# A change to a kernel

A Trainium2 kernel in raw Bass. Each change is traced through the code before it is run; then its result is given, and at the end why.

## The kernel

This version passes the check below. Parts that the changes do not touch are left out, as marked.

~~~python
from contextlib import ExitStack
import concourse.bass as bass
from concourse import mybir
F32 = mybir.dt.float32
F32R = mybir.dt.float32r
BF16 = mybir.dt.bfloat16
I32 = mybir.dt.int32
U32 = mybir.dt.uint32
ALU = mybir.AluOpType
ACT = mybir.ActivationFunctionType
AX = mybir.AxisListType
P = 128
HEADS = 16
# ... lines 14 to 21 left out
TOPK = 4
NV = 5
def decoder_layer(nc, x, fside, ctxw, Wqkv, bqkv, Wo, bo, gate_w, ebias, w1, w2, w3, sw1, sw2, sw3, out):
    B, S, D = x.shape
    C = D // P
    ST = S // P
    I2 = ctxw.shape[2]
    C2 = I2 // P
    E, _, F = w1.shape
    NT = B * ST
    T = B * S
    KF = [(k * P, min(P, F - k * P)) for k in range((F + P - 1) // P)]
    SH = sw1.shape[1] // F
    SCALE = float(HD) ** -0.5
    PW = ST * S - P * ST * (ST - 1) // 2
    RT = (TOPK * T + (P - 1) * E) // P
    RT += RT % 2
    assert D == 512 and S == 512 and HEADS * HD == D and I2 == 256 and sw1.shape[1] == SH * F
    x2_d = nc.dram_tensor("x2_d", [T, D], F32).ap()
    sx_d = nc.dram_tensor("sx_d", [T + P, D], F32).ap()
    with ExitStack() as ctx:
        def sb(name, shape, dt=F32, stack=ctx):
            return stack.enter_context(nc.sbuf_tensor(name, shape, dt))
        def sem(name):
# ... lines 46 to 51 stand in the diff
        sel = sb("sel", [P, C, P])
        tri16 = sb("tri16", [P, E, E])
        tri4 = sb("tri4", [P, 4, 4])
        upper = sb("upper", [P, P])
        k128 = sb("k128", [P, E, NT])
        jrow = sb("jrow", [P, P, 1])
# ... lines 58 to 62 left out
        score = sb("score", [P, NT, E])
        rank = sb("rank", [P, NT, E])
        chosen = sb("chosen", [P, NT, E])
        cwk = sb("cwk", [P, NT, TOPK])
        UPN, DNN = C * F, len(KF) * D
        WN = 2 * UPN + DNN
        room = sb("room", [P, max(2 * WN, 4 * C * D + D)])
        assert WN <= 3 * C * D
# ... lines 71 to 75 left out
        psR = [ctx.enter_context(nc.psum_tensor(f"psR{i}", [P, 512], F32)) for i in range(NR)]
        psA = ctx.enter_context(ExitStack())
        psST = psA.enter_context(nc.psum_tensor("psST", [P, 3 * 512], F32))
# ... lines 79 to 86 left out
        s_wlast = sem("s_wlast")
# ... lines 88 to 101 left out
        s_exp = sem("s_exp")
# ... lines 103 to 114 left out
        s_x2st = sem("s_x2st")
        MERGED = 8
        def quant_steps(n, cn):
            return ([("wtr", n, c) for c in range(cn)] + [("xtr", n, c) for c in range(cn)] + [("s", n)]
                    + [("ws", n), ("wq", n), ("wb", n)] + [("wqt", n, c) for c in range(cn)]
                    + [("xs", n), ("xq", n)] + [("xqt", n, c) for c in range(cn)] + [("h", n, i) for i in range(ST)])
        def quad(j):
            return (j + 2) % 4
# ... lines 123 to 129 stand in the diff
            return (kind, *(int(n) for n in ns))
        SEQ = [step(word) for word in (
            "xt:0 xt:1 xt:2 ln1 xt:3 wtr:0:0 qk:0 v:0 wtr:0:1 wtr:0:2 wtr:0:3 xtr:0:0 xtr:0:1 xtr:0:2 xtr:0:3 s:0 qk:1 "
            "v:1 ws:0 qk:2 wq:0 qk:3 wb:0 v:2 max:0 max:1 wqt:0:0 wqt:0:1 max:2 wqt:0:2 wqt:0:3 max:3 xs:0 qk:4 rows:0 "
# ... lines 134 to 152 stand in the diff
            def __init__(self, steps, start):
                self.steps, self.start, self.where, self.holder = steps, start, {}, []
                n = [0, 0, 0, 0]
                for x in steps:
                    self.where[x] = tuple(n)
                    used = TICKS.get(x[0], 0)
# ... lines 159 to 165 left out
        class At:
            def __init__(self, p, turn):
                self.p, self.turn = p, turn
            def value(self, which, local):
                p = self.p
                if self.turn is None:
# ... lines 172 to 179 left out
            def let_go(self, eng, x, more=0):
                if x[0] in BY_ACT:
                    eng.wait_ge(s_afree, self.value(2, self.p.where[x][2] + more + 1))
                else:
                    eng.wait_ge(s_dfree, self.value(1, self.p.where[x][1] + more + 1))
            def bank(self, x, more=0):
                return psR[(self.p.where[x][0] + more) % NR][:, :]
            def take_bank(self, pe, x, more=0):
                n = self.p.where[x][0] + more
                if n >= NR:
                    self.let_go(pe, *self.p.holder[n - NR])
                elif n == 0 and self.p.start[0]:
                    pe.wait_ge(s_dfree, self.value(1, 0))
                    apart(pe)
                    pe.wait_ge(s_afree, self.value(2, 0))
                return self.bank(x, more)
        A_ONLY = [x for x in SEQ if x[0] not in B_KINDS]
# ... lines 197 to 209 stand in the diff
        def passes(eng, walk):
            walk(first_pass.steps, 0, None, At(first_pass, None))
            with eng.Fori(1, B) as i:
                walk(both_pass.steps, i, i - 1, At(both_pass, i - 1))
            walk(last_pass.steps, None, B - 1, At(last_pass, None))
# ... lines 215 to 222 left out
        xs = sb("xs", [P, ST, D])
        xq = sb("xq", [P, ST, D], BF16)
        xqT = sb("xqT", [P, C, S], BF16)
        wqT = sb("wqT", [P, C, S], BF16)
        wsc_bc = sb("wsc_bc", [P, D])
        x2T = xs
        small = sb("small", [P, 16])
        biased = sb("biased", [P, ST, E])
        gmax = sb("gmax", [P, ST, 4])
        gpair = sb("gpair", [P, ST * 16])
        gpair2 = sb("gpair2", [P, ST * 16])
        grank = sb("grank", [P, ST, 4])
        cwt = sb("cwt", [P, ST, E])
        wsum = sb("wsum", [P, ST])
        epair = xs[:, 0:2, :].rearrange("p a n -> p (a n)")
        epair2 = xs[:, 2:4, :].rearrange("p a n -> p (a n)")
# ... lines 239 to 254 left out
        xT = sa("xT", [P, C, S])
        v_s = sa("v_s", [P, ST, D])
        qhl = sa("qhl", [P, 2, 2, S], F32R)
        qst = sa("qst", [P, 2, 4, S], F32R)
        kst = sa("kst", [P, 2, 4, S], F32R)
        pT = sa("pT", [P, 4, PW])
        nm = sa("nm", [P, HEADS, ST])
        nmh = sa("nmh", [4 * ST, 2, P], F32R)
        nml = sa("nml", [4 * ST, 2, P], F32R)
        rden = sa("rden", [P, S])
        otu = sa("otu", [P, C, S])
        scr_d = nc.dram_tensor("scr_d", [2 * C, 2, P, S], F32).ap()
# ... lines 267 to 271 left out
        KOFF = [0, S, 2 * S, 2 * S - P]
        def mid(t, k):
            return t.rearrange("p a (o b) -> p a o b", o=1).to_broadcast([P, t.shape[1], k, t.shape[2]])
        def last(t, k):
            return t.rearrange("p a (b o) -> p a b o", o=1).to_broadcast([P, t.shape[1], t.shape[2], k])
        def front(t, n):
            return t.rearrange("p (o a) b -> p o a b", o=1).to_broadcast([P, n, t.shape[1], t.shape[2]])
        def as4(t, n, a, b):
            return t[:, 0:n * a * b].rearrange("p (n a b) -> p n a b", a=a, b=b)
        def bias_row(b, lo):
            return b[lo:lo + D].rearrange("(a n) -> a n", a=1).to_broadcast([P, D])
        s_w = sem("s_w")
        s_slotld = sem("s_slotld")
        sw1_v = sw1.rearrange("(c p) (s f) -> p s c f", p=P, f=F)
        sw3_v = sw3.rearrange("(c p) (s f) -> p s c f", p=P, f=F)
# ... lines 287 to 300 left out
        silg = se("silg", [P, F])
        hg = se("hg", [P, F])
# ... lines 303 to 312 left out
        FG = 2
        WK = NT * TOPK * E
        wa, wb_ = work[:, 0:WK], work[:, WK:2 * WK]
        assert 2 * WK <= 2 * ST * D
# ... lines 317 to 322 left out
        assert OWN + OHA <= ST * D and ST * D + OHB <= 2 * ST * D + ST * I2 + ST * D
# ... lines 324 to 346 left out
        w1_s, w3_s = (sb(n, [P, 2, 2, C, F], F32R, stW) for n in ("w1_s", "w3_s"))
# ... lines 348 to 354 left out
        psTX, psUA, psUB, psTH, psY0 = (
            psE.enter_context(nc.psum_tensor(n, [P, 512], F32)) for n in ("psTX", "psUA", "psUB", "psTH", "psY0"))
        psP, psQ, psY1 = psR
        psY = [psY0, psY1]
# ... lines 359 to 375 left out
        s_up = sem("s_up")
        s_sil = sem("s_sil")
# ... lines 378 to 460 left out
        def _(sp):
# ... lines 462 to 473 left out
            def shared_expert(s):
                rows = sw2[s * F:(s + 1) * F, :]
# ... lines 476 to 491 left out
            def between(n, s):
                if (n, s) == (MERGED, 0):
                    sp.wait_ge(s_x2st, 16 * B)
# ... lines 495 to 502 left out
            sp.dma_start(bo_bc[:, :], bias_row(bo, 0)).then_inc(s_wlast, 16)
            sp.dma_start(wo_s[:, :, :], Wo.rearrange("(c p) n -> p c n", p=P)).then_inc(s_wlast, 16)
            sp.dma_start(ebias_bc[:, :], ebias.rearrange("(a n) -> a n", a=1).to_broadcast([P, E])).then_inc(s_wlast, 16)
            def walk(steps, a, b, at):
# ... lines 507 to 518 left out
                for x in steps:
# ... lines 520 to 524 left out
                    elif x[0] == "qk" and x[1] % 2:
# ... lines 526 to 532 left out
                        if g >= 2:
                            sp.wait_ge(s_st, a * (2 * HEADS) + 8 * (g - 1))
# ... lines 535 to 544 left out
                    elif x == ("ready",):
                        attention_over(sp)
                        sp.wait_ge(s_x2st, 16 * (B - 1))
# ... lines 548 to 554 left out
                    elif x[0] == "ln2":
                        sp.wait_ge(s_x2, b + 1)
                        apart(sp)
                        sp.dma_start(x2_v[:, bass.ds(b, 1)], x1[:, :, :]).then_inc(s_x2st, 16)
# ... lines 559 to 566 left out
            for g in range(NT // FG):
                rows = slice(FG * g, FG * (g + 1))
                sp.dma_start(fin[:, rows, :], sx_v[:, rows]).then_inc(s_cin[g], 16)
            for g in range(NT // FG):
                rows = slice(FG * g, FG * (g + 1))
                sp.wait_ge(s_cy, FG * (g + 1))
                sp.dma_start(o_v[:, rows], fin[:, rows, :]).then_inc(s_out, 16)
            sp.wait_ge(s_out, 16 * (NT // FG))
        @block.gpsimd
        def _(pool):
            n = [0]
            def fill(t, v):
# ... lines 579 to 617 left out
            def walk(steps, a, b, at):
                for x in steps:
# ... lines 620 to 623 left out
                    elif x[0] == "scores":
                        h = x[1]
                        for m, blocks in enumerate((((0, 1),), ((S, 1), (2 * S - P, 2)))):
                            pool.wait_ge(s_exp, a * (2 * HEADS) + 2 * h + m + 1)
# ... lines 628 to 632 left out
                        if 6 <= h < 6 + ST:
                            i = h - 6
                            if i == 0:
                                if b is None:
                                    pool.wait_ge(s_wlast, 48)
# ... lines 638 to 674 left out
            for g in range(NT // FG):
                rows = slice(FG * g, FG * (g + 1))
                pool.wait_ge(s_cv, g + 1)
                pool.tensor_tensor(rs2[:, rows], ve[:, rows], halfn[:, 0:FG], ALU.pow).then_inc(s_cp, 1)
        @block.scalar
        def _(act):
            def split(e, buf, which):
                act.wait_ge(s_w, e * 64 + 64)
                apart(act)
                for n in which:
                    raw, hi, lo = parts(buf)[n]
                    act.copy(hi, raw).then_inc(s_whi, 1)
# ... lines 687 to 689 left out
            def gate(h):
                act.wait_ge(s_up, h + 1)
                act.activation(silg[:, :], psUA[:, 0:F], ACT.Silu).then_inc(s_sil, 1)
            def half(kind, n, s, par):
                if kind == "ha":
                    if is_last(n, NT) and s == SH - 1:
                        act.wait_ge(s_up, NH - 1)
                        split(SH, 0, UP)
# ... lines 698 to 703 left out
                if is_last(n, NT) and s == SH - 1:
                    act.wait_ge(s_dn, NH - 1)
                    split(SH, 0, DOWN)
            def one(j, par, facts):
                if_first(act, facts, split, UP)
# ... lines 709 to 716 left out
                if_first(act, facts, split, DOWN)
# ... lines 718 to 726 left out
            def walk(steps, a, b, at):
                for x in steps:
                    if x[0] in BY_ACT:
                        act.wait_ge(s_rfull, at.ticket(x) + 1)
                        t, c = at.bank(x), x[-1]
                        if x[0] == "xt":
                            act.copy(xT[:, c, :], t).then_inc(s_afree, 1)
                        elif x[0] in ("wqt", "xqt"):
                            act.copy((wqT if x[0] == "wqt" else xqT)[:, c, :], t.bitcast(BF16)[:, 0:S]).then_inc(s_afree, 1)
                        elif x[0] == "x2t":
                            act.copy(x2T[:, c, :], t).then_inc(s_afree, 1)
                        elif x[0] == "lg":
                            act.copy(lgT[:, :], t[0:E, :]).then_inc(s_afree, 1)
                        else:
                            act.activation(score[:, bass.ds(b * ST, ST), :].rearrange("p n e -> p (n e)"), t[:, 0:ST * E],
                                           ACT.Sigmoid).then_inc(s_afree, 1)
                    elif x[0] == "qk":
                        n = x[1]
                        m = n // 2 + C * (n % 2)
                        act.wait_ge(s_rfull, at.ticket(x) + 1)
                        if n >= 2:
                            act.wait_ge(s_scr, a * (32 * C) + 32 * (n // 2))
                        act.activation(qhl[:, n % 2, 0, :], at.bank(x), ACT.Identity,
                                       bias=bqk[:, m:m + 1]).then_inc(s_qkhi, 1)
                    elif x[0] == "scores":
                        h = x[1]
                        if h >= 4:
                            act.wait_ge(s_pv, a * (HEADS // 2) + h // 2 - 1)
                            apart(act)
                        for m, (lo, hi) in enumerate(((0, S), (S, PW))):
                            act.wait_ge(s_st, a * (2 * HEADS) + 2 * h + m + 1)
                            act.activation(pT[:, h % 4, lo:hi], psST[:, lo:hi], ACT.Exp, scale=SCALE).then_inc(s_exp, 1)
                    elif x[0] == "weigh" and x[1] % 4 == 3:
                        act.wait_ge(s_pv, a * (HEADS // 2) + x[1] // 2 + 1)
# ... lines 761 to 763 left out
                    elif x[0] == "split":
                        split(x[1], x[1], UP + DOWN)
                    elif x == ("lead",):
                        high_x(0, 0)
                    elif x[0] in ("ha", "hb"):
                        half(*x, x[1] % 2)
                    elif x[0] == "a2":
                        at.let_go(act, ("h", 0, ST - 1))
# ... lines 772 to 780 left out
        def _(pe):
            SPLIT = [(0, 0), (1, 0), (0, 1)]
            def counts():
                pe.wait_ge(s_dve, last_pass.end()[3])
                pe.wait_ge(s_afree, last_pass.end()[2])
                pe.matmul(psP[:, 0:NE], upper[:, :], chosen[:, :, :].rearrange("p n e -> p (n e)"), start=True, stop=True)
                pe.matmul(psQ[:, 0:NE], ones[:, :], chosen[:, :, :].rearrange("p n e -> p (n e)"), start=True,
# ... lines 788 to 798 left out
            def up(par, buf):
                for t, w in ((psUA, w1_s), (psUB, w3_s)):
                    for c in range(C):
                        for n, (a_, b_) in enumerate(SPLIT):
                            mm = pe.matmul(t[:, 0:F], xgT[:, par, a_, c * P:(c + 1) * P], w[:, buf, b_, c, :],
# ... lines 804 to 824 left out
            def half(kind, n, s, par):
                if kind == "ha":
                    if s == 0:
                        pe.wait_ge(s_xe, n + 1)
                    if n == 0:
                        pe.wait_ge(s_wlo, 2 * (s + 1))
                    if not (is_first(n) and s == 0):
                        pe.wait_ge(s_hm, SH * n + s)
                    up(par, s)
                    return
# ... lines 835 to 840 stand in the diff
                elif not is_first(n):
                    down_shared(n - 1, SH - 1, 1 - par)
                turned(SH * n + s)
            def between(n, s):
                if (n, s) == (MERGED, 1):
                    counts()
                for m in FILLS.get((n, 0) if s else (n - 1, 1), []):
# ... lines 848 to 857 left out
            def down_routed(j, par, regs):
                pe.wait_ge(s_ht, j + (NH + 1))
                pe.wait_ge(s_ye, NT if is_first(j) else j + (NT - 1))
                apart(pe)
                pe.wait_ge(s_w2lo, regs[0])
                down(psY[par], bass.ds(regs[1], 1))
            def one(j, par, state):
# ... lines 865 to 868 left out
                if not is_last(j, RT):
                    gathered(j + 1, 1 - par)
                if is_first(j):
                    down_shared(NT - 1, SH - 1, 1 - par)
                after = registers(j + 1) if j + 1 < RT else None
                if not is_first(j):
# ... lines 875 to 880 stand in the diff
                return mm
            pe.wait_ge(s_const, 15)
            pe.wait_ge(s_wfirst, 32)
            for c in range(C):
                mm = pe.transpose(psOT[:, c * E:(c + 1) * E], gw[:, c * P:(c + 1) * P], ident[0:E, 0:E])
            mm.then_inc(s_gw, 1)
            pe.wait_ge(s_gwT, 3)
            def walk(steps, a, b, at):
# ... lines 889 to 892 left out
                group = {}
                for x in steps:
                    if x == ("ready",):
                        pe.wait_ge(s_zero, 1)
                    elif x == ("lead",):
                        loaded(0)
# ... lines 899 to 904 stand in the diff
                    if b is None and x in (("qk", 0), ("v", 0), ("wo", 0)):
                        pe.wait_ge(*{"qk": (s_wqk, 32), "v": (s_wv, 32), "wo": (s_wlast, 48)}[kind])
                    if x == ("xt", 0):
                        pe.wait_ge(s_x, 16 * (a + 1))
                    elif x in (("qk", 0), ("h", 0, 0), ("h", 1, 0), ("wo", 0), ("lg",), ("lgt",)):
                        at.let_go(pe, {"qk": ("xt", C - 1), "h": ("xqt", n, (C2 if n else C) - 1), "wo": ("bc", C - 1),
                                       "lg": ("x2t", C - 1), "lgt": ("lg",)}[kind])
                        apart(pe)
                    elif x == ("wtr", 0, 0):
                        pe.wait_ge(s_bw, 32 * b + 32)
                    elif kind == "xtr" and c == 0:
                        pe.wait_ge(s_qin, 2 * b + n + 1)
                    elif kind in ("ws", "wb"):
                        pe.wait_ge(s_diag, 4 * b + 2 * n + 1 + (kind == "wb"))
                    elif kind in ("wqt", "xqt") and c == 0:
                        pe.wait_ge(s_quant, 4 * b + 2 * n + 1 + (kind == "xqt"))
                    elif x == ("x2t", 0):
# ... lines 922 to 924 left out
                    elif kind == "scores" and n % 4 == 0:
                        pe.wait_ge(s_mrow[n // 4 % 2], 32 * (2 * a + n // 8 + 1))
                    elif x == ("bc", 0):
                        pe.wait_ge(s_rden, a + 1)
                    elif kind == "rows":
                        at.let_go(pe, ("max", 4 * n + 3), ST - 1)
                        apart(pe)
                    if kind in ONE:
                        t = at.take_bank(pe, x)
                    if kind in ("rows", "lgt"):
                        apart(pe)
# ... lines 936 to 942 left out
                    elif kind == "max":
                        i, j = n // 4 % 2, n % 4
                        for q in range(ST):
                            t = at.take_bank(pe, x, q)
# ... lines 947 to 949 left out
                            pe.matmul(t[:, q * P:(q + 1) * P], identb[:, :], mask_qk[:, :], start=False,
                                      stop=True).then_inc(s_rfull, 1)
                    elif kind == "rows":
                        mm = pe.transpose(t[0:4 * ST, 0:P], nm[:, 4 * n:4 * n + 4, :].rearrange("p h q -> p (h q)"),
                                          ident[:, :])
                    elif kind == "scores":
                        i, j = n // 4 % 2, n % 4
                        for kb in (0, 3, 1, 2):
                            if n and kb in (0, 3):
                                pe.wait_ge(s_exp, a * (2 * HEADS) + 2 * n - (kb == 0))
                            o, w = (KOFF[kb], S - kb * P) if kb < 3 else (KOFF[3] - P, 2 * P)
                            mm = pe.matmul(psST[:, o:o + w], kst[0:98, i, j, kb * P:(kb + 1) * P], qst[0:98, i, j, S - w:S],
# ... lines 962 to 964 left out
                    elif kind == "weigh":
                        p_, part = divmod(n, 2)
                        g, two = divmod(p_, 2)
                        pe.wait_ge(s_sel, a * (3 * HEADS) + 6 * p_ + (6 if part else 4))
                        if n % 4 == 0 and g:
                            pe.wait_ge(s_ot, a * C + g)
                        if n == 0:
                            at.let_go(pe, ("v", ST - 1))
                        pair = [(2 * p_ + m, 2 * two + m) for m in range(2)]
                        for kb in ((1, 2, 3) if part else (0,)):
                            cols = slice(KOFF[kb], KOFF[kb] + S - kb * P)
                            for h, j in pair:
                                pe.matmul(psOT[HD * j:HD * (j + 1), kb * P:S], v_s[:, kb, h * HD:(h + 1) * HD],
                                          pT[:, h % 4, cols], start=(kb == 0), stop=(kb == ST - 1), skip_group_check=True)
                            for h, j in pair:
                                q0 = HD * quad(j)
                                mm = pe.matmul(psDEN[q0:q0 + HD, kb * P:S], hot[:, g, :], pT[:, h % 4, cols],
# ... lines 982 to 985 left out
                    elif kind == "bc":
                        mm = product(t, [(sel[:, n, :], rden[:, :])])
                    elif kind == "wo":
                        mm = product(t, [(otu[:, k, n * P:(n + 1) * P], wo_s[:, k, :]) for k in range(C)])
                    elif kind == "wtr":
                        mm = transposes(t, wc if n else wf, c)
                    elif kind == "xtr":
                        mm = transposes(t, h1 if n else x1, c)
                    elif kind in ("ws", "xs"):
                        w = I2 if n else D
                        mm = product(t[:, 0:w], [(ones[:, :], dg[:, int(kind == "xs"), 0:w])])
                    elif kind == "wb":
                        mm = product(t, [(ones[:, :], dg[:, 0, :])])
                    elif kind in ("wqt", "xqt"):
                        mm = transposes(t.bitcast(BF16)[:, 0:S], xq, c, identb)
                    elif kind == "h":
                        mm = product(t, [(xqT[:, k, c * P:(c + 1) * P], wqT[:, k, :]) for k in range(C2 if n else C)])
                    elif kind == "x2t":
                        mm = transposes(t, x1, n)
                    elif kind == "lg":
                        mm = product(t[0:E, :], [(gwT[:, k, :], x2T[:, k, :]) for k in range(C)])
                    elif kind == "lgt":
                        for i in range(ST):
                            mm = pe.transpose(t[:, i * E:(i + 1) * E], lgT[:, i * P:(i + 1) * P], ident[0:E, 0:E])
                    if kind in ONE:
# ... lines 1011 to 1015 left out
        def _(dve):
# ... lines 1017 to 1021 left out
            def split(e, buf, which):
                for n in which:
                    raw, hi, lo = parts(buf)[n]
                    dve.wait_ge(s_whi, e * 3 + (n + 1))
                    apart(dve)
                    dve.tensor_tensor(lo, raw, hi.bitcast(F32), ALU.subtract).then_inc(s_wlo if n in UP else s_w2lo, 1)
# ... lines 1028 to 1033 left out
            def places():
                cnt = offs[:, NT, :].rearrange("p (e o) -> p e o", o=1)
                pv = wa[:, 0:E * NT].rearrange("p (e k) -> p e k", e=E)
                link(dve.tensor_tensor(pv, cnt.to_broadcast([P, E, NT]), k128[:, :, :], ALU.is_gt))
# ... lines 1038 to 1040 left out
                link(dve.tensor_tensor(pe2, ntile[:, :].rearrange("p (o e) -> p o e", o=1).to_broadcast([P, E, E]),
                                       tri16[:, :, :], ALU.mult))
# ... lines 1043 to 1045 left out
                link(dve.scalar_tensor_tensor(out=pos[:, :, :], in0=base[:, :].rearrange("p (o e) -> p o e", o=1).to_broadcast([P, NT, E]),
                                              scalar=float(P), in1=pos[:, :, :], op0=ALU.mult, op1=ALU.add))
            def slots():
                isk = as4(wa, NT, TOPK, E)
                tmp = as4(wb_, NT, TOPK, E)
                link(dve.tensor_tensor(isk, mid(rank[:, :, :], TOPK), front(krow[:, :, :], NT), ALU.is_equal))
# ... lines 1052 to 1056 left out
                assert step[0] == NLOW, step[0]
                link(dve.tensor_scalar(hi_i[:, :, :], posk_i[:, :, :], 7, None, ALU.logical_shift_right))
                link(dve.tensor_copy(hi_f[:, :, :], hi_i[:, :, :]))
                link(dve.tensor_copy(vals[:, :, :, 2], cwk[:, :, :]))
                link(dve.tensor_tensor(cwr[:, :, :], cwk[:, :, :], vals[:, :, :, 2], ALU.subtract))
# ... lines 1062 to 1064 left out
            def filled(m):
                if m:
                    dve.wait_ge(s_ohb, m)
                    apart(dve)
                if m >= 2:
                    dve.wait_ge(s_ohm, m - 1)
                dve.tensor_tensor(ohJ[:, :, :], jrow[:, 0:RT, :].rearrange("p r o -> p o r").to_broadcast([P, TOPK, RT]),
                                  hi_f[:, m, :].rearrange("p (k o) -> p k o", o=1).to_broadcast([P, TOPK, RT]),
                                  ALU.is_equal).then_inc(s_ohj, 1)
                dve.wait_ge(s_ohj, m + 1)
                dve.tensor_tensor(ohB[:, m % 2],
                                  ohJ[:, :, :].rearrange("p k (o r) -> p k o r", o=1).to_broadcast([P, TOPK, NV, RT]),
                                  vals[:, m].rearrange("p k (v o) -> p k v o", o=1).to_broadcast([P, TOPK, NV, RT]),
                                  ALU.mult).then_inc(s_ohb, 1)
            def owners():
                pj = work[:, 0:RT * E].rearrange("p (j e) -> p j e", e=E)
                link(dve.tensor_tensor(pj, tend[:, :].rearrange("p (o e) -> p o e", o=1).to_broadcast([P, RT, E]),
                                       jrow[:, 0:RT, :].to_broadcast([P, RT, E]), ALU.is_le))
                link(dve.tensor_reduce(need_f[:, :], pj, AX.X, ALU.add))
            def firsts():
# ... lines 1085 to 1094 left out
                link(dve.tensor_tensor(run_f[:, 0:NG], jrow[:, GSTART:RT:GROUP, 0], tend[:, E - 1:E].to_broadcast([P, NG]),
# ... lines 1096 to 1116 left out
            def between(n, s):
                stage = {(MERGED, 1): totals, (MERGED + 1, 0): places, (MERGED + 1, 1): slots, (NT - 2, 1): owners,
                         (NT - 1, 0): firsts, (NT - 1, 1): sources}.get((n, s))
                for m in FILLS.get((n, s), []):
# ... lines 1121 to 1127 left out
            def gated(h):
                dve.wait_ge(s_sil, h + 1)
                dve.tensor_tensor(hg[:, :], silg[:, :], psUB[:, 0:F], ALU.mult).then_inc(s_hm, 1)
            def weighted(j):
                dve.wait_ge(s_sil, j + NH + 1)
                dve.scalar_tensor_tensor(out=hg[:, :], in0=silg[:, :], scalar=cws[:, j:j + 1], in1=psUB[:, 0:F],
# ... lines 1134 to 1145 left out
            def half(kind, n, s, par):
                if kind == "ha":
                    if is_last(n, NT) and s == SH - 1:
                        split(SH, 0, UP)
# ... lines 1150 to 1156 left out
                if is_last(n, NT) and s == SH - 1:
                    split(SH, 0, DOWN)
            def one(j, par, facts):
                if_first(dve, facts, split, UP)
# ... lines 1161 to 1167 left out
                if_first(dve, facts, split, DOWN)
# ... lines 1169 to 1175 left out
            def walk(steps, a, b, at):
# ... lines 1177 to 1182 left out
                def after():
                    dve.wait_ge(s_dve, at.ordered(x) + k[0])
# ... lines 1185 to 1189 left out
                def normalise(r, signal):
# ... lines 1191 to 1193 left out
                    apart(dve)
# ... lines 1195 to 1205 left out
                def scaled(dst, src, t, m, sc, rc):
                    w = dst.shape[2]
                    done(dve.tensor_tensor(dst, src, t[:, 0:w].rearrange("p (a n) -> p a n", a=1).to_broadcast([P, ST, w]),
                                           ALU.mult))
                    dve.wait_ge(s_dfree, at.freed(x) + 1)
# ... lines 1211 to 1216 left out
                    for i in range(ST):
                        made(dve.tensor_scalar(v[:, i, :], v[:, i, :], rc[:, i:i + 1], QMAX, ALU.mult, ALU.min))
                    after()
                    made(dve.tensor_scalar(v, v, -QMAX, ROUND, ALU.max, ALU.add))
                    after()
                    dve.tensor_scalar(q, v, -ROUND, None, ALU.add).then_inc(s_quant, 1)
# ... lines 1223 to 1246 stand in the diff
                    link(dve.reciprocal(wsum[:, :], wsum[:, :]))
                    link(dve.tensor_tensor(cwt[:, :, :], cwt[:, :, :],
                                           wsum[:, :].rearrange("p (n o) -> p n o", o=1).to_broadcast([P, ST, E]), ALU.mult))
                    link(dve.tensor_tensor(as4(epair, ST, TOPK, E), mid(rank_, TOPK), front(krow[:, :, :], ST), ALU.is_equal))
                    link(dve.tensor_tensor(as4(epair, ST, TOPK, E), as4(epair, ST, TOPK, E), mid(cwt[:, :, :], TOPK), ALU.mult))
                    link(dve.tensor_reduce(cwk_, as4(epair, ST, TOPK, E), AX.X, ALU.add))
                for x in steps:
# ... lines 1254 to 1256 left out
                    w, cn = (I2, C2) if n else (D, C)
# ... lines 1258 to 1260 left out
                    elif kind == "split":
                        split(n, n, UP + DOWN)
                    elif kind == "lead":
                        low_x(0, 0)
                    elif kind in ("ha", "hb"):
                        half(*x, x[1] % 2)
                    if kind in BY_ACT or kind in ("ready", "split", "lead", "ha", "hb"):
                        continue
                    if kind in ONE:
                        dve.wait_ge(s_rfull, at.ticket(x) + 1)
                        t = at.bank(x)
# ... lines 1272 to 1276 left out
                    elif kind == "v":
                        if b is None and n == 0:
                            dve.wait_ge(s_wv, 32)
                        done(dve.tensor_tensor(v_s[:, n, :], t, bv_bc[:, :], ALU.add))
                    elif kind == "max":
                        for q in range(ST):
                            dve.wait_ge(s_rfull, at.ticket(x) + (q + 1))
                            done(dve.tensor_reduce(nm[:, n, q:q + 1], at.bank(x, q)[:, 0:(q + 1) * P], AX.X, ALU.max,
                                                   negate=True))
                    elif kind == "rows":
# ... lines 1287 to 1290 left out
                    elif kind == "weigh" and n == HEADS - 1:
                        dve.wait_ge(s_pv, a * (HEADS // 2) + HEADS // 2)
                        dve.reciprocal(rden[:, :], psDEN[:, :]).then_inc(s_rden, 1)
                    elif kind == "bc":
                        dve.wait_ge(s_ot, a * C + C)
                        done(dve.tensor_tensor(otu[:, n, :], otu[:, n, :], t, ALU.mult))
                    elif kind == "wo":
                        dve.wait_ge(s_xrb, ST * (a + 1))
                        done(dve.tensor_tensor(xr[:, n, :], xr[:, n, :], t, ALU.add))
                    elif kind == "ln1":
                        dve.wait_ge(s_dfree, at.freed(x))
                        normalise(xr, s_qin)
                    elif kind in ("wtr", "xtr"):
                        am = amw if kind == "wtr" else amx
                        done(dve.tensor_reduce(am[:, c:c + 1], t, AX.X, ALU.max, apply_absolute_value=True))
                    elif kind == "s":
                        dve.wait_ge(s_dfree, at.freed(x))
# ... lines 1308 to 1325 left out
                    elif kind == "ws":
                        made(scaled(xs[:, :, 0:w], wc[:, :, :] if n else wf[:, :, :], t, amw, wsc, rws))
# ... lines 1328 to 1333 left out
                    elif kind == "wq":
                        dve.wait_ge(s_dve, at.ordered(x))
                        quantised(xs[:, :, 0:w], xq[:, :, 0:w], rws)
                    elif kind == "wb":
                        done(dve.tensor_copy(wsc_bc[:, :], t))
                    elif kind == "xs":
                        made(scaled(xs[:, :, 0:w], gate_half if n else x1[:, :, :], t, amx, xsc, rxs))
                    elif kind == "xq":
                        dve.wait_ge(s_dve, at.ordered(x))
                        apart(dve)
                        dve.wait_ge(s_rfull, at.ticket(("wqt", n, cn - 1)) + 1)
                        apart(dve)
                        quantised(xs[:, :, 0:w], xq[:, :, 0:w], rxs)
# ... lines 1347 to 1349 left out
                    elif kind == "a2":
                        dve.wait_ge(s_silu, b + 1)
                        dve.tensor_tensor(gate_half, gate_half, h1[:, :, I2:D], ALU.mult).then_inc(s_qin, 1)
                        dve.wait_ge(s_qin, 2 * b + 2)
                    elif kind == "ln2":
                        dve.wait_ge(s_dfree, at.freed(x))
                        made(dve.tensor_tensor(h1[:, :, :], h1[:, :, :], x1[:, :, :], ALU.add))
                        after()
# ... lines 1358 to 1370 stand in the diff
            shared(dve, half, between)
            tiles(dve, one, tile_facts(dve, 0))
            cc = [0]
            def counted(ins):
                ins.then_inc(s_cc, 1)
                cc[0] += 1
            def centred(g):
                rows = slice(FG * g, FG * (g + 1))
                dve.wait_ge(s_cp, g + 1)
                dve.scalar_tensor_tensor(out=nb[:, rows], in0=mv2[:, rows, 0], scalar=-1.0, in1=rs2[:, rows],
                                         op0=ALU.mult, op1=ALU.mult).then_inc(s_cn, 1)
            for g in range(NT // FG):
                rows = slice(FG * g, FG * (g + 1))
# ... lines 1384 to 1390 left out
                dve.tensor_scalar(ve[:, rows], mv2[:, rows, 1], LN_EPS, None, ALU.add).then_inc(s_cv, 1)
# ... lines 1392 to 1397 left out
def kernel(**inputs):
# ... lines 1399 to 1408 left out
    for i, (shape, dtype) in enumerate(_OUTS):
        dt = _mybir.dt.from_np(_np.dtype(dtype))
        args.append(nc.dram_tensor(f"out_{i}_dram", shape, dt, kind="ExternalOutput").ap())
    decoder_layer(nc, *args)
    r = _run(nc, [arrays], core_ids=[0])
    got = tuple(r.results[0][f"out_{i}_dram"] for i in range(len(_OUTS)))
    return got[0]
~~~

## The check

Each version is built for the chip and then run in the instruction-level simulator with its race detector on. The run must end, and the outputs must be finite and agree with the reference within bounds. A version can fail by a data race, a semaphore race, a deadlock, NaN or inf, wrong values, a read of memory that it has not written, or a refusal by the build. The simulator fills memory that was never written with NaN and refuses most reads of bytes that still belong to an earlier tile.

## Change 1, to the kernel above

~~~diff
--- before.py
+++ after.py
@@ -46,6 +46,7 @@
             return ctx.enter_context(nc.semaphore(name))
         ident = sb("ident", [P, P])
         identb = sb("identb", [P, P], BF16)
+        keep = identb[:, :].rearrange("p (o n) -> p o n", o=1).to_broadcast([P, 2, P])
         ones = sb("ones", [P, P])
         mask_qk = sb("mask_qk", [P, P], BF16)
         hot = sb("hot", [P, 4, 32])
@@ -123,7 +124,7 @@
         def merge(*lists):
             return [x for items in lists for x in items]
         b_steps = [("ln1",)] + quant_steps(0, C) + [("a2",)] + quant_steps(1, C2) + [("ln2",)] + [
-            ("x2t", c) for c in range(C)] + [("lg",), ("lgt",), ("route",)]
+            ("x2t", c) for c in range(C)] + [("lg",), ("lgt",)] + [("route", i) for i in range(4)]
         B_KINDS = {x[0] for x in b_steps}
         def step(word):
             kind, *ns = word.split(":")
@@ -134,19 +135,18 @@
             "xq:0 qk:5 v:3 scores:0 xqt:0:0 xqt:0:1 max:4 xqt:0:2 scores:1 max:5 xqt:0:3 scores:2 max:6 h:0:0 h:0:1 "
             "h:0:2 h:0:3 weigh:0 max:7 a2 wtr:1:0 weigh:1 wtr:1:1 xtr:1:0 xtr:1:1 scores:3 s:1 rows:1 qk:6 weigh:2 "
             "ws:1 wq:1 qk:7 scores:4 wb:1 weigh:3 wqt:1:0 max:8 scores:5 max:9 wqt:1:1 xs:1 scores:6 weigh:4 scores:7 "
-            "max:10 max:11 weigh:5 xq:1 weigh:6 rows:2 weigh:7 max:12 xqt:1:0 max:13 scores:8 max:14 xqt:1:1 scores:9 "
+            "max:10 max:11 weigh:5 xq:1 weigh:6 rows:2 weigh:7 fill:2 fill:3 max:12 xqt:1:0 max:13 scores:8 max:14 xqt:1:1 scores:9 "
             "max:15 h:1:0 scores:10 rows:3 h:1:1 h:1:2 weigh:8 h:1:3 scores:11 weigh:9 ln2 scores:12 weigh:10 "
             "scores:13 weigh:11 scores:14 weigh:12 weigh:13 scores:15 x2t:0 x2t:1 x2t:2 weigh:14 x2t:3 weigh:15 lg "
-            "bc:0 bc:1 lgt bc:2 bc:3 route wo:0 wo:1 wo:2 wo:3 ").split()]
+            "bc:0 bc:1 lgt bc:2 bc:3 route:0 route:1 route:2 route:3 fill:0 fill:1 wo:0 wo:1 wo:2 wo:3 ").split()]
         assert [x for x in SEQ if x[0] in B_KINDS] == b_steps
         assert len(set(SEQ)) == len(SEQ)
         ONE = {"xt", "qk", "v", "rows", "bc", "wo", "wtr", "xtr", "ws", "wb", "wqt", "xs", "xqt", "h", "x2t", "lg", "lgt"}
         TICKS = {"max": ST, **dict.fromkeys(ONE, 1)}
-        CHAIN = {"rows": 1, "ln1": 11, "ln2": 12, "s": None, "ws": ST + 2, "wq": ST + 1, "xs": 3, "xq": ST + 1,
-                 "route": 24}
+        CHAIN = {"rows": 1, "ln1": 11, "ln2": 12, "s": None, "ws": ST + 2, "wq": ST + 1, "xs": 3, "xq": ST + 1}
         BY_ACT = {"xt", "wqt", "xqt", "x2t", "lg", "lgt"}
         def chain(x):
-            return {0: 3 + 2 * C, 1: 3 + 2 * C2}[x[1]] if x[0] == "s" else CHAIN.get(x[0], 0)
+            return {0: 3 + 2 * C, 1: 3 + 2 * C2}[x[1]] if x[0] == "s" else ((8, 5, 3, 8)[x[1]] if x[0] == "route" else CHAIN.get(x[0], 0))
         def apart(eng):
             eng.sem_inc(s_apart, 1)
         class Pass:
@@ -197,13 +197,15 @@
         first_pass = Pass(A_ONLY, (0, 0, 0, 0))
         both_pass = Pass(SEQ, first_pass.end())
         ending = [("ready",)] + [step(word) for word in (
-            "split:0 lead ln1 ha:0:0 wtr:0:0 wtr:0:1 wtr:0:2 hb:0:0 wtr:0:3 xtr:0:0 split:1 xtr:0:1 xtr:0:2 xtr:0:3 "
-            "s:0 ha:0:1 hb:0:1 ws:0 ha:1:0 wq:0 hb:1:0 wb:0 ha:1:1 wqt:0:0 wqt:0:1 hb:1:1 wqt:0:2 wqt:0:3 xs:0 ha:2:0 "
-            "xq:0 hb:2:0 ha:2:1 xqt:0:0 xqt:0:1 xqt:0:2 xqt:0:3 hb:2:1 h:0:0 h:0:1 h:0:2 h:0:3 a2 wtr:1:0 ha:3:0 "
-            "wtr:1:1 xtr:1:0 xtr:1:1 hb:3:0 s:1 ha:3:1 hb:3:1 ws:1 ha:4:0 wq:1 hb:4:0 ha:4:1 wb:1 wqt:1:0 hb:4:1 "
-            "wqt:1:1 xs:1 ha:5:0 xq:1 hb:5:0 ha:5:1 xqt:1:0 xqt:1:1 hb:5:1 h:1:0 h:1:1 h:1:2 ha:6:0 h:1:3 ln2 hb:6:0 "
-            "ha:6:1 x2t:0 hb:6:1 x2t:1 ha:7:0 x2t:2 x2t:3 hb:7:0 lg ha:7:1 lgt route hb:7:1 ").split()]
-        assert [x for x in ending if x[0] in B_KINDS] == b_steps
+            "split:0 wtr:0:0 wtr:0:1 wtr:0:2 fill:0 fill:1 fill:2 lead ln1 fill:3 fill:4 ha:0:0 hb:0:0 wtr:0:3 xtr:0:0 "
+            "split:1 xtr:0:1 xtr:0:2 xtr:0:3 s:0 fill:5 fill:6 ha:0:1 hb:0:1 ws:0 ha:1:0 wq:0 hb:1:0 wb:0 ha:1:1 "
+            "wqt:0:0 wqt:0:1 hb:1:1 wqt:0:2 wqt:0:3 xs:0 ha:2:0 xq:0 hb:2:0 ha:2:1 xqt:0:0 xqt:0:1 xqt:0:2 xqt:0:3 "
+            "hb:2:1 h:0:0 h:0:1 h:0:2 h:0:3 a2 wtr:1:0 ha:3:0 wtr:1:1 xtr:1:0 xtr:1:1 hb:3:0 s:1 ha:3:1 hb:3:1 ws:1 "
+            "ha:4:0 wq:1 hb:4:0 ha:4:1 wb:1 wqt:1:0 hb:4:1 wqt:1:1 xs:1 ha:5:0 xq:1 hb:5:0 ha:5:1 xqt:1:0 xqt:1:1 "
+            "hb:5:1 h:1:0 h:1:1 h:1:2 ha:6:0 h:1:3 ln2 hb:6:0 ha:6:1 fill:7 fill:8 fill:9 x2t:0 x2t:1 x2t:2 x2t:3 "
+            "fill:10 lg hb:6:1 lgt ha:7:0 route:0 hb:7:0 route:1 ha:7:1 route:2 hb:7:1 route:3 ").split()]
+        assert [x for x in ending if x[0] in B_KINDS and x[0] not in ("ln1", "wtr")] == [
+            x for x in b_steps if x[0] not in ("ln1", "wtr")]
         assert [x for x in ending if x[0] in ("ha", "hb")] == [
             (half_, n, s) for n in range(MERGED) for s in range(SH) for half_ in ("ha", "hb")]
         last_pass = Pass(ending, both_pass.end(B - 1))
@@ -835,6 +837,7 @@
                 if s == SH - 1 and not is_last(n, NT):
                     loaded(n + 1)
                 if s == SH - 1 and is_last(n, NT):
+                    clocked(40)
                     gathered(0, 0)
                 if s:
                     down_shared(n, s - 1, par)
@@ -875,6 +878,9 @@
                     down_routed(j - 1, 1 - par, before)
                 turned(j + NH)
                 return regs, after
+            def clocked(n):
+                for i in range(n):
+                    pe.matmul(psUA[:, F:F + P], identb[:, :], identb[:, :], start=True, stop=True)
             def product(out_, pairs):
                 for n, (l, r) in enumerate(pairs):
                     mm = pe.matmul(out_, l, r, start=(n == 0), stop=(n == len(pairs) - 1))
@@ -899,6 +905,14 @@
                     elif x[0] in ("ha", "hb"):
                         half(*x, x[1] % 2)
                     if x[0] in ("ready", "lead", "ha", "hb", "split"):
+                        continue
+                    if x[0] == "fill":
+                        if a is None:
+                            clocked(8)
+                        else:
+                            for i in range(4):
+                                pe.matmul(psST[:, PW:PW + S // 2].rearrange("p (o n) -> p o n", o=2), identb[:, :], keep,
+                                          start=True, stop=True)
                         continue
                     kind, n = x[0], (x[1] if len(x) > 1 else None)
                     c = x[2] if len(x) > 2 else None
@@ -1223,24 +1237,28 @@
                 def link(ins):
                     made(ins)
                     after()
-                def ranks(out_, val, tri, m, t1, t2):
+                def earlier_equal(val, tri, m, t1):
                     link(dve.tensor_tensor(as4(t1, ST, m, m), mid(val, m), last(val, m), ALU.is_equal))
                     link(dve.tensor_tensor(as4(t1, ST, m, m), as4(t1, ST, m, m), front(tri, ST), ALU.mult))
+                def ranks(out_, val, m, t1, t2):
                     link(dve.tensor_tensor(as4(t2, ST, m, m), mid(val, m), last(val, m), ALU.is_gt))
                     link(dve.tensor_tensor(as4(t1, ST, m, m), as4(t1, ST, m, m), as4(t2, ST, m, m), ALU.add))
                     link(dve.tensor_reduce(out_, as4(t1, ST, m, m), AX.X, ALU.add))
-                def route(score_, rank_, chosen_, cwk_):
+                grouped = biased[:, :, :].rearrange("p n (g r) -> p (n g) r", g=4)
+                def best_groups(score_):
                     link(dve.tensor_tensor(biased[:, :, :], score_,
                                            ebias_bc[:, :].rearrange("p (o e) -> p o e", o=1).to_broadcast([P, ST, E]), ALU.add))
-                    grouped = biased[:, :, :].rearrange("p n (g r) -> p (n g) r", g=4)
                     link(dve.tensor_reduce(gmax[:, :, :].rearrange("p n g -> p (n g)"), grouped, AX.X, ALU.max))
-                    ranks(grank[:, :, :], gmax[:, :, :], tri4[:, :, :], 4, gpair, gpair2)
+                    earlier_equal(gmax[:, :, :], tri4[:, :, :], 4, gpair)
+                    ranks(grank[:, :, :], gmax[:, :, :], 4, gpair, gpair2)
                     link(dve.tensor_scalar(grank[:, :, :], grank[:, :, :], 2.0, None, ALU.is_lt))
+                def only_these():
                     spread = grank[:, :, :].rearrange("p n (g o) -> p (n g) o", o=1).to_broadcast([P, ST * 4, 4])
                     link(dve.tensor_tensor(grouped, grouped, spread, ALU.mult))
                     link(dve.tensor_scalar(grank[:, :, :], grank[:, :, :], BIG, -BIG, ALU.mult, ALU.add))
                     link(dve.tensor_tensor(grouped, grouped, spread, ALU.add))
-                    ranks(rank_, biased[:, :, :], tri16[:, :, :], E, epair, epair2)
+                    earlier_equal(biased[:, :, :], tri16[:, :, :], E, epair)
+                def weights_of(score_, rank_, chosen_, cwk_):
                     link(dve.tensor_scalar(chosen_, rank_, float(TOPK), None, ALU.is_lt))
                     link(dve.tensor_tensor(cwt[:, :, :], chosen_, score_, ALU.mult))
                     link(dve.tensor_reduce(wsum[:, :], cwt[:, :, :], AX.X, ALU.add))
@@ -1358,13 +1376,20 @@
                         asked[0] = 3
                         normalise(h1, s_x2)
                     elif kind == "route":
-                        at.let_go(dve, ("lgt",))
-                        apart(dve)
-                        dve.wait_ge(s_x2st, 16 * b + 16)
-                        apart(dve)
                         rows = bass.ds(b * ST, ST)
-                        dve.wait_ge(s_wlast, 48)
-                        route(score[:, rows, :], rank[:, rows, :], chosen[:, rows, :], cwk[:, rows, :])
+                        if n == 0:
+                            at.let_go(dve, ("lgt",))
+                            apart(dve)
+                            dve.wait_ge(s_x2st, 16 * b + 16)
+                            apart(dve)
+                            dve.wait_ge(s_wlast, 48)
+                            best_groups(score[:, rows, :])
+                        elif n == 1:
+                            only_these()
+                        elif n == 2:
+                            ranks(rank[:, rows, :], biased[:, :, :], E, epair, epair2)
+                        else:
+                            weights_of(score[:, rows, :], rank[:, rows, :], chosen[:, rows, :], cwk[:, rows, :])
                     want = chain(x)
                     assert k[0] == want, (x, k[0], want)
             passes(dve, walk)
~~~

### Trace

1. The diff, in order.
 - `keep`: a zero-step view of `identb`, [P, 2, P].
 - `b_steps`: `("route",)` becomes four steps.
 - `SEQ`: adds fill:2, fill:3 after weigh:7, and fill:0, fill:1 before wo:0.
 - `CHAIN`/`chain`: the route count 24 becomes (8, 5, 3, 8).
 - `ending`: wtr:0:0 to 0:2 move ahead of ln1; fills 0 to 10 are added; the x2t/lg/lgt/route steps move; the assert is relaxed for ln1 and wtr.
 - PE `half`: `clocked(40)` before `gathered(0, 0)`.
 - `clocked`: matmuls into `psUA[:, F:F+P]`.
 - PE `walk`: a fill branch, writing `psST[:, PW:PW+256]` or calling `clocked(8)`.
 - DVE: `route` is cut into four functions, and its waits move under n == 0.

2. `keep`. It broadcasts bf16 `identb` over a middle dim with step 0 and count 2. The fill output is viewed as [P, 2, 128], so the shapes match at 256 columns. It is a moving operand in SBUF with partitions in dim 0. `identb` already serves the max and xqt matmuls; the fills come later in the PE queue, after the start waits such as `pe.wait_ge(s_const, 15)`.

3. The psST fill region. PW = 4·512 − 128·6 = 1280, so the fill covers columns 1280 to 1535 of a 1536-column tensor, inside bounds. Those columns lie in bank 2 (1024 to 1535), beside the kb = 2 scores at 1024 to 1279. Can ACT still be reading bank 2 in `act.activation(pT[...], psST[:, lo:hi], ACT.Exp ...)`? Before fill:2 stands weigh:7: p_ = 3, part = 1, so it waits s_sel ≥ 48a + 24, which is head 7's third gpsimd count at three per head. Gpsimd waits s_exp ≥ 32a + 2·7 + 2 for that head's second half. The latest scores before it is scores:7, so its Exp has ended. For fill:0, weigh:15 waits 48a + 48, covering head 15. The next scores are on the same PE queue, and matmuls there complete in order. The psST fills are ordered.

4. Counts for route. Part 0: biased 1, gmax 1, `earlier_equal` 2, `ranks` 3, is_lt 1, total 8. Part 1: 3 + 2 = 5. Part 2: 3. Part 3: chosen, cwt, wsum, reciprocal, cwt, is_equal, mult, reduce = 8. The sum is 24, as before. Each op goes through `link`, which ends in `after()`, so a later part starts after the earlier part's last result. `epair` lies over `xs`, which is also `x2T`; the lgt `let_go` stays in part 0, ahead of the first `epair` write. The DVE assert `k[0] == want` gives 0 == 0 for a fill.

5. Walks and the moved steps. On ACT, DVE and PE the tuple `("fill", i)` is either handled or matches nothing printed. wtr:0:0 before ln1: PE waits s_bw ≥ 32b + 32 and takes psR banks. NR is 3, from `psP, psQ, psY1 = psR`, so three transposes fit before the lead. DVE sees the same order and reduces into `amw`, which ln1 is not seen to use. The SP lines that load `wf` are left out, so no cycle can be shown.

6. The place of psUA at the start of the ending. psUA belongs to the psE set that follows psA, and fill:0 to fill:4 write it before ha:0:0. Are psA's readers finished? The wo steps wait `let_go` of bc, whose DVE step follows s_ot ≥ aC + C, and bc waits s_rden; Exp is covered in step 3. The earlier readers are therefore done. The value of F is left out, so whether F + 128 ≤ 512 cannot be checked here; the printed bound WN ≤ 6144 alone does not decide it.

7. fill:5 and fill:6 stand after hb:0:0. That half ends in `turned(0)`, which transposes `hg`; its wait is left out. DVE writes `hg` only after s_sil ≥ 1, that is, after Silu has read psUA. These two look ordered.

8. fill:7 to fill:9 stand after ha:6:1 and before hb:6:1. ha:6:1 runs `up(...)` into `psUA[:, 0:F]`, and ACT then runs `act.wait_ge(s_up, h + 1)` and `act.activation(silg[:, :], psUA[:, 0:F], ACT.Silu)`. Does anything hold PE between the two? The fill branch has no wait, so PE goes from the last `up` matmul straight into 24 matmuls on `psUA[:, F:F+P]`. If ACT calls `gate` in its hb half, the x2t and lg copies placed between would order ACT after those fills; that line is left out, so this place stays open.

9. `clocked(40)` is decided without that line. In the ending PE runs ha:7:1, whose `half` returns right after `up(par, s)`. route:2 does nothing on PE. hb:7:1 enters with n = 7, s = 1: the first test is false, and the second gives `clocked(40)` at once. The only wait tied to Silu's end, the one for `hg`, can come only in `turned(15)`, after `clocked`, `gathered` and `down_shared`. s_up reaches 16 at the end of ha:7:1, which releases ACT's Silu for h = 15. That Silu reads `psUA[:, 0:F]` while PE is free to write columns F to F+127.

10. Do disjoint columns save it? psUA is [P, 512] fp32, 2048 bytes, exactly one bank. Both accesses cover all 128 partitions, so they share that bank in every quadrant. The Trainium skill's PSUM page says a TensorE write and a ScalarE read in one bank and quadrant at the same time collide even on different columns, and that guarding must go by bank rather than by address. Nothing orders Silu 15 against the forty matmuls; they are forty matmuls of 128 columns against a read of F columns, released at the same moment.

11. Values. The fills use start=True and clear written-bits over the bank, but each psUA group is complete before a fill, and the next `up` presumably starts its own group. The bytes 0:F are untouched, so in bytes alone the values would hold.

12. Weighing. The route split, the psST fills and the moved wtr steps hold on the printed lines. `clocked(40)` leaves PE and ACT unordered on psUA's single bank on every schedule, and fill:7 to fill:9 may do the same earlier. The forecast is a race report of the PSUM bank kind. The doubt left is whether the detector works by bank or by byte.

Verdict before the run: it fails with a data race (chance of passing: 32 in 100).

### Result

The version failed with a data race.

~~~text
PsumBankConflict: PSUM bank conflict (core 0): Activation READ(psUA) and the earlier PE WRITE(psUA) both use PSUM bank 4, partitions 0-31, and nothing orders them: the earlier instruction is PE instruction #2865 and engine Activation is only synchronized with PE instructions through #2843.
Prior Instruction I-13129 :  PE Matmult out=[dt.float32@psUA_set+352:[[512, 128], [1, 128]]] in=[dt.bfloat16@identb_set:[[128, 128], [1, 128]], dt.bfloat16@identb_set:[[128, 128], [1, 128]]] start_tensor_calc=True stop_tensor_calc=True tile_size=(128, 128) tile_position=(0, 0) 
Current Instruction I-2323 : ACT Activation wait:S[s_up]>=14 out=[dt.float32@silg_set:[[352, 128], [1, 352]]] in=[dt.float32@psUA_set:[[512, 128], [1, 352]], 0, 1, 0] func=ActivationFunctionType.Silu  update:S[s_sil]++1
~~~

## Trying a fix

Step 8 left this place open. The message names PE's write `psUA_set+352`, 128 columns wide, and ACT's Silu read of columns 0 to 351, both in PSUM bank 4. Its wait `s_up>=14` makes it h = 13, the product of ha:6:1. ACT knows of PE only through #2843, while #2865 comes later, so the writer is likely in fill:7 to fill:9, added straight after ha:6:1. Disjoint columns do not help, as step 10 says. `clocked(40)` repeats the slip: it runs in the hb half of the last n of NT, before `turned` waits for `hg`. PE has to wait for that Silu's `s_sil` count: SH * 6 + 2 before fill:7, NH before the forty. Waits keep the fills where the change put them.

~~~diff
--- before.py
+++ after.py
@@ -838,4 +838,5 @@
                     loaded(n + 1)
                 if s == SH - 1 and is_last(n, NT):
+                    pe.wait_ge(s_sil, NH)
                     clocked(40)
                     gathered(0, 0)
@@ -909,4 +910,6 @@
                     if x[0] == "fill":
                         if a is None:
+                            if x[1] == 7:
+                                pe.wait_ge(s_sil, SH * 6 + 2)
                             clocked(8)
                         else:
~~~

Each wait puts PE's writes after the Silu that reads the bank. The next `s_sil` increment needs an `up` that PE issues later, so neither wait is a semaphore race. Fill:8 to fill:10 follow fill:7 in the queue. The risk is a deadlock if ACT reaches its gate only in hb, behind x2t; but ACT knew PE only through #2843, which suggests that the gate stands in ha. Left-out lines before the last gate, and a hidden later fault, remain. Chance of passing: 86 in 100.

The patched version passed the check.

The run confirms that PE's wait on `s_sil` clears the reported conflict, and that neither wait deadlocks; no chip ran it. It cures the fault and keeps every fill, giving up the overlap of those fills with the Silu. The wait on `NH` also holds `gathered(0, 0)` back. No run tested that hunk alone, so its need is not proven. That ACT's gate stands in ha was inferred from the message, its line being left out.

## Why change 1 failed

The rule is the Trainium skill's PSUM page's: a bank is guarded per quadrant, not per address. In the base kernel psUA's next writer is the next `up`, behind `pe.wait_ge(s_hm, SH * n + s)`, and DVE raises `s_hm` only after waiting for `s_sil`. Fill:7 to fill:9 run before that wait. By the same page a chip could be harmed: a TensorE write during a ScalarE read of one bank and quadrant raises PSUM_COLLISION, and the read mostly gets wrong data.

The trace in hindsight. The forecast of a bank race was right, and the rule of step 10 holds, but the trace pinned the wrong site; the pair reported is the one step 8 left open.

Step 9 is false in "the second gives `clocked(40)` at once" at n = 7. `between` uses (MERGED, 1) and (MERGED + 1, 0) with MERGED = 8, so NT exceeds 8; n = 7 runs `loaded(8)`, and the burst comes at n = NT - 1. So "the first test is false" is wrong there too, and so is the claim that the wait for `hg` after Silu 15 can come only after `clocked`. The end of step 10, that nothing orders Silu 15 against the forty matmuls, falls with it: the `s_hm` waits of the later `up` calls put Silu 15 ahead of that burst. Step 12's "on every schedule" rested on this and is not shown. The Silu at risk is that of the last half, likely and not shown by a run; the patched version makes PE wait for it.

Step 8's doubt is settled as far as the message goes: ACT had not yet synchronized with the x2t transposes, so its gate likely stands in ha. The patched version's end without a deadlock agrees. Step 6's doubt: F = 352, so F + 128 = 480 fits in 512. Step 12's doubt: the checker goes by bank. Step 3's `s_sel` increments and step 7's wait rested on left-out lines.

To carry over. When filler matmuls are added to keep TensorE busy, check for each place which other engine may still be reading or writing the target's PSUM bank in the same 32-partition quadrant, whatever the columns, and which wait orders it. Check against the loop bounds in which trip a guarded call really runs.
